# A change to a kernel

A Trainium2 kernel in raw Bass. Each change is traced through the code before it is run; then its result is given, and at the end why.

## The inputs

From the reference program:

~~~python
kernel_name = 'mk_vit_tower_cls_d2_tok_img512_r4_6244b1'
~~~

The reference program's inputs, by name, type and shape:

~~~text
x: float32 [32, 3, 64, 64]
cls_tok: float32 [1, 1, 128]
L0_tok_W: float32 [128, 768]
L0_tok_b: float32 [128]
L0_attn_wq: complex64 [8, 16, 16]
L0_attn_wk: complex64 [8, 16, 16]
L0_attn_wv: complex64 [8, 16, 16]
L0_attn_w1: complex64 [128, 128]
L0_attn_w2: complex64 [128, 128]
L0_attn_gn_scale: float32 [128]
L0_attn_gn_bias: float32 [128]
L0_ffn_gate_w: float32 [8, 128]
L0_ffn_gate_b: float32 [8]
L0_ffn_sw1: float32 [2, 512, 128]
L0_ffn_sb1: float32 [2, 512]
L0_ffn_sw2: float32 [2, 128, 512]
L0_ffn_sb2: float32 [2, 128]
L0_ffn_rw1: float32 [8, 512, 128]
L0_ffn_rb1: float32 [8, 512]
L0_ffn_rw2: float32 [8, 128, 512]
L0_ffn_rb2: float32 [8, 128]
L1_attn_w_qkv: float32 [128, 1536]
L1_attn_b_qkv: float32 [1536]
L1_attn_th1: float32 [8, 8]
L1_attn_th2: float32 [8, 8]
L1_attn_w_out: float32 [512, 128]
L1_attn_b_out: float32 [128]
L1_ffn_Wg: float32 [128, 32]
L1_ffn_W1: float32 [32, 128, 128]
L1_ffn_b1: float32 [32, 128]
L1_ffn_W2: float32 [32, 128, 128]
L1_ffn_b2: float32 [32, 128]
~~~

## The kernel

This version passes the check below. Parts that the changes do not touch are left out, as marked.

~~~python
from contextlib import ExitStack
import numpy as np
import concourse.bass as bass
from concourse import mybir
F32 = mybir.dt.float32
I32 = mybir.dt.int32
U32 = mybir.dt.uint32
ALU = mybir.AluOpType
ACT = mybir.ActivationFunctionType
AX = mybir.AxisListType
B, S, D = 32, 17, 128
T = B * S
IMGS = 7
GT = IMGS * S
G = -(-T // GT)
KC = 6
H, E16 = 8, 16
EA, FF, FC = 10, 512, 4
NS = 2
ER = EA - NS
DH = 64
HALF = T // 2
HC = 4
EM = 32
CAP = int(np.ceil(1.25 * 2 * T / EM))
EPS = 1e-5
RSQRT_SEED = 0x5F3759DF
def rows(g):
    return min(GT, T - g * GT)
def cols(g):
    return slice(g * GT, g * GT + rows(g))
def build(nc, dram, out):
    with ExitStack() as ctx:
        def sb(name, shape, dt=F32):
            return ctx.enter_context(nc.sbuf_tensor(name, shape, dt))
        def sem(name):
            return ctx.enter_context(nc.semaphore(name))
        ps = ctx.enter_context(nc.psum_tensor("ps", [128, 8, 512], F32))
        patchesT = sb("patchesT", [128, KC, T])
        patch_w = sb("patch_w", [128, KC, D])
        embed_ind = sb("embed_ind", [2, GT])
        embed_rows = sb("embed_rows", [2, D])
        ident = sb("ident", [128, 128])
        w_proj = sb("w_proj", [128, 6, 128])
        w_vg = sb("w_vg", [128, 3 * D])
        w_ret_out = sb("w_ret_out", [128, D])
        gn_scale = sb("gn_scale", [GT, D])
        gn_bias = sb("gn_bias", [GT, D])
        sign = sb("sign", [128, 1])
        decay = sb("decay", [GT, 4, 2, GT])
        gate_w = sb("gate_w", [128, ER])
        gate_b = sb("gate_b", [GT, ER])
        iota = sb("iota", [GT, EM])
# ... lines 54 to 65 left out
        block_scaled = sb("block_scaled", [GT, GT])
        router_w = sb("router_w", [128, EM])
        before = sb("before", [GT, GT])
        ones = sb("ones", [GT, GT])
        moe_b1 = sb("moe_b1", [128, EM])
        moe_b2 = sb("moe_b2", [EM, D])
        w1_slot = [sb(f"w1_slot{s}", [128, FF]) for s in range(2)]
        w2_slot = [sb(f"w2_slot{s}", [128, FC, D]) for s in range(2)]
        m1_slot = [sb(f"m1_slot{s}", [128, D]) for s in range(4)]
        m2_slot = [sb(f"m2_slot{s}", [128, D]) for s in range(4)]
        h = sb("h", [GT, G, D])
        xn = sb("xn", [GT, G, D])
        xT = sb("xT", [128, T])
        bn = sb("bn", [GT, G, 6])
        mv = sb("mv", [GT, G, 2])
        ln_var = sb("ln_var", [GT, G])
        ln_tmp = sb("ln_tmp", [GT, G])
        ln_rstd = sb("ln_rstd", [GT, G])
        kT = sb("kT", [128, 2, T])
        qab = sb("qab", [128, 4, T])
        vg = sb("vg", [GT, G, 3 * D])
        sd = sb("sd", [GT, 2, 4, 2, 2, GT])
        y = sb("y", [GT, G, D])
        yc = sb("yc", [GT, G, D])
        gate = sb("gate", [GT, G, D])
        gate_s = sb("gate_s", [GT, G, D])
        gate_o = sb("gate_o", [GT, G, D])
        gn_sum = sb("gn_sum", [GT, G * H])
        gn_tmp = sb("gn_tmp", [GT, G * H])
        gn_rstd = sb("gn_rstd", [GT, G * H])
        zT = sb("zT", [128, T])
        hT = sb("hT", [128, 2, FC, T])
        probs = sb("probs", [GT, G, EM])
        picked = sb("picked", [GT, G, EM])
        onehot = sb("onehot", [GT, G, EM])
# ... lines 101 to 103 left out
        r_max = sb("r_max", [GT, G])
        r_sum = sb("r_sum", [GT, G])
        weight = sb("weight", [GT, G, EM])
        weight0 = sb("weight0", [GT, G, EA])
        weightT = sb("weightT", [EM, T])
        fallback = sb("fallback", [GT, G])
        kept = sb("kept", [GT, G])
# ... lines 111 to 116 left out
        pT = sb("pT", [HC * S, 2, 2, GT])
        aoT = sb("aoT", [128, 2, 4, GT])
        ymoe = sb("ymoe", [GT, G, D])
        qT = qab
        k1T = hT[:, 0]
        v1 = patchesT[0:GT].rearrange("p c t -> p (c t)")[:, 0:G * H * DH].rearrange(
            "p (g f) -> p g f", g=G)
        sd_flat = sd[:, :].rearrange("p a b c d n -> p (a b c d n)")
        dots_m = sd_flat[:, 0:16 * GT].rearrange("p (a e c n) -> p a e c n", a=2, e=2, c=4)
        attnX = sd_flat[:, 16 * GT:32 * GT].rearrange("p (a e c n) -> p a e c n", a=2, e=2, c=4)
        rT = hT[:, 1]
        small = ["patches", "patch_w", "embed_ind", "embed_rows", "ident", "w_proj", "w_vg", "w_ret_out",
                 "gn_scale", "gn_bias", "sign", "decay", "gate_w", "gate_b", "iota", "b1_cols", "b2_rows",
                 "w_qkv", "b_qk", "b_v", "th1", "th2", "sel_m", "sel_hm", "w_out", "b_out", "block",
                 "block_scaled", "router_w", "before", "ones", "moe_b1", "moe_b2"]
        loaded = {n: sem("ld_" + n) for n in small}
        w1_loaded = [sem(f"w1_loaded{s}") for s in range(2)]
        w2_loaded = [sem(f"w2_loaded{s}") for s in range(2)]
        m_loaded = [sem(f"m_loaded{s}") for s in range(4)]
        zeroed = sem("zeroed")
        dve_step = sem("dve_step")
        embed_done = sem("embed_done")
        xn_ready = sem("xn_ready")
# ... lines 140 to 157 left out
        ret_done = sem("ret_done")
# ... lines 159 to 161 left out
        weight_ready = sem("weight_ready")
        w_turned = sem("w_turned")
        wT_ready = sem("wT_ready")
# ... lines 165 to 186 left out
        hadd = sem("hadd")
        picked_ready = sem("picked_ready")
        rank_done = sem("rank_done")
        mup_done = sem("mup_done")
        mhid_ready = sem("mhid_ready")
        mdown_done = sem("mdown_done")
        mdown_used = sem("mdown_used")
        result_ready = sem("result_ready")
        stored = sem("stored")
        blk = ctx.enter_context(nc.Block())
        def here(eng, *names):
            for n in names:
                eng.wait_ge(loaded[n], 16)
        def halves(ap):
            return ap.rearrange("p (a n) -> p a n", a=2)
        @blk.sync
        def _(sp):
            def load(name, dst, src):
                sp.dma_start(dst, src).then_inc(loaded[name], 16)
            load("patch_w", patch_w[:], dram["patch_w"])
            load("patches", patchesT[:], dram["patchesT"])
            load("ident", ident[:], dram["ident"])
            load("w_proj", w_proj[:], dram["w_proj"])
            load("w_vg", w_vg[:], dram["w_vg"])
            load("decay", decay[:], dram["decay"])
            load("w_ret_out", w_ret_out[:], dram["w_ret_out"])
            for s in range(2):
                sp.dma_start(w1_slot[s][:], dram["w1"][:, s, :]).then_inc(w1_loaded[s], 16)
                sp.dma_start(w2_slot[s][:], dram["w2"][:, s]).then_inc(w2_loaded[s], 16)
            load("w_qkv", w_qkv[:], dram["w_qkv"])
            load("w_out", w_out[:], dram["w_out"])
            for s in range(4):
                sp.dma_start(m1_slot[s][:], dram["m1"][:, s, :]).then_inc(m_loaded[s], 16)
                sp.dma_start(m2_slot[s][:], dram["m2"][:, s, :]).then_inc(m_loaded[s], 16)
            with sp.Fori(0, (EA - 2) // 2) as k:
                for s in range(2):
                    sp.wait_ge(up_done, k * (2 * FC) + FC * (s + 1))
                    sp.dma_start(w1_slot[s][:], dram["w1"][:, bass.ds(k * 2 + (2 + s), 1), :].rearrange(
                        "p a f -> p (a f)")).then_inc(w1_loaded[s], 16)
                    sp.wait_ge(down_done, k * (2 * G) + G * (s + 2))
                    sp.dma_start(w2_slot[s][:], dram["w2"][:, bass.ds(k * 2 + (2 + s), 1)].rearrange(
                        "p a c f -> p (a c) f")).then_inc(w2_loaded[s], 16)
            with sp.Fori(0, (EM - 4) // 4) as k:
                for s in range(4):
                    sp.wait_ge(mdown_done, k * (4 * G) + G * (s + 2))
                    sp.dma_start(m1_slot[s][:], dram["m1"][:, bass.ds(k * 4 + (4 + s), 1), :].rearrange(
                        "p a f -> p (a f)")).then_inc(m_loaded[s], 16)
                    sp.dma_start(m2_slot[s][:], dram["m2"][:, bass.ds(k * 4 + (4 + s), 1), :].rearrange(
                        "p a f -> p (a f)")).then_inc(m_loaded[s], 16)
            for g in range(G):
                sp.wait_ge(result_ready, g + 1)
                sp.dma_start(out[g * GT:g * GT + rows(g), :], ymoe[0:rows(g), g, :]).then_inc(stored, 16)
            sp.wait_ge(stored, 16 * G)
        @blk.gpsimd
        def _(pool):
            def load(name, dst, src):
                pool.dma_start(dst, src).then_inc(loaded[name], 16)
            nc.gpsimd.memset(h[:, G - 1, :], 0.0)
            nc.gpsimd.memset(vg[:, G - 1, :], 0.0)
            nc.gpsimd.memset(y[:, G - 1, :], 0.0)
            nc.gpsimd.memset(probs[:], 0.0)
            nc.gpsimd.memset(weight0[:], 1.0).then_inc(zeroed, 1)
            load("embed_rows", embed_rows[:], dram["embed_rows"])
            load("embed_ind", embed_ind[:], dram["embed_ind"])
            load("sign", sign[:], dram["sign"])
            load("gn_scale", gn_scale[:], dram["gn_scale"].partition_broadcast(GT))
            load("gn_bias", gn_bias[:], dram["gn_bias"].partition_broadcast(GT))
            load("gate_w", gate_w[:], dram["gate_w"])
            load("gate_b", gate_b[:], dram["gate_b"].partition_broadcast(GT))
            load("iota", iota[:], dram["iota"])
            load("b1_cols", b1_cols[:], dram["b1_cols"])
            load("b2_rows", b2_rows[:], dram["b2_rows"])
            load("th1", th1[:], dram["th1"].partition_broadcast(GT))
            load("th2", th2[:], dram["th2"])
            load("sel_m", sel_m[:], dram["sel_m"])
            load("sel_hm", sel_hm[:], dram["sel_hm"])
            load("b_qk", b_qk[:], dram["b_qk"])
            load("b_v", b_v[:], dram["b_v"].partition_broadcast(GT))
            load("b_out", b_out[:], dram["b_out"].partition_broadcast(GT))
            load("block", block[:], dram["block"])
            load("block_scaled", block_scaled[:], dram["block_scaled"])
            load("router_w", router_w[:], dram["router_w"])
            load("before", before[:], dram["before"])
            load("ones", ones[:], dram["ones"])
            load("moe_b1", moe_b1[:], dram["moe_b1"])
            load("moe_b2", moe_b2[:], dram["moe_b2"])
            pool.wait_ge(gexp_ready, 1)
            nc.gpsimd.tensor_scalar(gate[:], gate[:], 1.0, None, ALU.add).then_inc(gexp1_ready, 1)
            pool.wait_ge(grecip_ready, 1)
            nc.gpsimd.tensor_tensor(gate[:], gate[:], vg[:, :, 2 * D:3 * D], ALU.mult).then_inc(pool_step, 1)
            pool.wait_ge(pool_step, 1)
            here(pool, "gn_scale", "gn_bias")
            nc.gpsimd.tensor_tensor(gate_s[:], gate[:], gn_scale[:].unsqueeze(1).to_broadcast([GT, G, D]),
                                    ALU.mult).then_inc(gates_ready, 1)
            nc.gpsimd.tensor_tensor(gate_o[:], gate[:], gn_bias[:].unsqueeze(1).to_broadcast([GT, G, D]),
                                    ALU.mult).then_inc(gates_ready, 1)
            here(pool, "th1", "th2", "sel_m", "sel_hm")
            nc.gpsimd.tensor_tensor(mix_w[:].rearrange("p h g m -> p (h g) m"),
                                    th1[:].unsqueeze(2).to_broadcast([GT, H * H, S]),
                                    sel_m[:].unsqueeze(1).to_broadcast([GT, H * H, S]),
                                    ALU.mult).then_inc(mixw_ready, 1)
            nc.gpsimd.tensor_tensor(expand_w[:].rearrange("p c h n -> p (c h) n"),
                                    th2[:].rearrange("p c h -> p (c h)").unsqueeze(2).to_broadcast([HC * S, 2 * H, GT]),
                                    sel_hm[:].unsqueeze(1).to_broadcast([HC * S, 2 * H, GT]),
                                    ALU.mult).then_inc(mixw_ready, 1)
        @blk.scalar
        def _(act):
            def turn_out(layer):
                for g in range(G):
                    act.wait_ge(xn_turned, layer * G + g + 1)
                    nc.scalar.copy(xT[:, cols(g)], ps[:, 5 + g % 2, 0:rows(g)]).then_inc(xT_ready, 1)
            turn_out(0)
            here(act, "sign")
# ... lines 300 to 325 left out
            def gelu(e, parity, first=False):
                for c in range(FC):
                    act.wait_ge(up_done, e * FC + (c + 1))
                    nc.scalar.activation(halves(hT[:, parity, c, :]), ps[:, 2 * (c % 2):2 * (c % 2) + 2, 0:HALF],
                                         ACT.Gelu, bias=b1_cols[:, bass.ds(e * FC + c, 1)]).then_inc(hid_ready, 1)
# ... lines 331 to 346 left out
            for i in range(G + 2):
# ... lines 348 to 359 left out
                if i < G:
                    n = rows(i)
                    act.wait_ge(mix_read, i + 1)
                    nc.scalar.activation(sm_e[0:n, i % 2], sm_e[0:n, i % 2], ACT.Exp).then_inc(sme_ready, 1)
            turn_out(3)
            act.wait_ge(shifted, 2)
            nc.scalar.activation(probs[:], probs[:], ACT.Exp).then_inc(exp_ready, 1)
            def relu(e, parity):
                act.wait_ge(mup_done, e + 1)
                nc.scalar.activation(halves(rT[:, parity, :]), ps[:, 2 * parity:2 * parity + 2, 0:HALF], ACT.Relu,
                                     bias=moe_b1[:, bass.ds(e, 1)]).then_inc(mhid_ready, 1)
            here(act, "moe_b1")
            relu(0, 0)
            for g in range(G):
                act.wait_ge(w_turned, G + g + 1)
                nc.scalar.copy(weightT[0:EM, cols(g)], ps[0:EM, 5 + g % 2, 0:rows(g)]).then_inc(wT_ready, 1)
            with act.Fori(0, (EM - 4) // 4) as k:
                for s in range(1, 5):
                    relu(k * 4 + s, s % 2)
            for e in range(EM - 3, EM):
                relu(e, e % 2)
        @blk.vector
        def _(dve):
            steps = [0]
            def step(ins):
                steps[0] += 1
                ins.then_inc(dve_step, 1)
                dve.wait_ge(dve_step, steps[0])
            def rsqrt(out_, var, tmp):
                step(nc.vector.tensor_scalar(out_.bitcast(I32), var.bitcast(I32), -0.5, float(RSQRT_SEED),
                                             ALU.mult, ALU.add))
                for _ in range(3):
                    step(nc.vector.tensor_tensor(tmp, out_, out_, ALU.mult))
                    step(nc.vector.scalar_tensor_tensor(tmp, tmp, -0.5, var, ALU.mult, ALU.mult))
                    step(nc.vector.scalar_tensor_tensor(out_, tmp, 1.5, out_, ALU.add, ALU.mult))
# ... lines 395 to 564 left out
            step(nc.vector.tensor_tensor(probs[:], probs[:], r_sum[:].unsqueeze(2).to_broadcast([GT, G, EM]),
                                         ALU.mult))
            dve.wait_ge(rank_done, 1)
            nc.vector.scalar_tensor_tensor(weight[:, 0:G - 1, :].rearrange("p g e -> p (g e)"),
                                           ps[0:GT, 5, 0:(G - 1) * EM], float(CAP),
                                           picked[:, 0:G - 1, :].rearrange("p g e -> p (g e)"),
                                           ALU.is_lt, ALU.mult)
            nc.vector.tensor_copy(weight[:, G - 1, :], picked[:, G - 1, :])
            step(nc.vector.tensor_copy(r_max[:], r_sum[:]))
            step(nc.vector.scalar_tensor_tensor(weight[0:n, G - 1, :], ps[0:n, 5, (G - 1) * EM:G * EM],
                                                float(CAP), picked[0:n, G - 1, :], ALU.is_lt, ALU.mult))
            nc.vector.tensor_tensor(weight[:], weight[:], probs[:], ALU.mult).then_inc(weight_ready, 1)
            dve.wait_ge(weight_ready, 2)
            step(nc.vector.tensor_reduce(r_max[:], weight[:], AX.X, ALU.add))
            nc.vector.tensor_scalar(fallback[:], r_max[:], 1e-12, None, ALU.is_le)
            step(nc.vector.tensor_scalar(kept[:], r_max[:], 1e-12, None, ALU.is_gt))
            for g in range(G):
                n = rows(g)
                dve.wait_ge(mdown_done, g + 1)
                nc.vector.tensor_copy(ymoe[0:n, g, :], ps[0:n, 4 + 3 * (g % 2), 0:D]).then_inc(mdown_used, 1)
            with dve.Fori(0, EM // 2) as k:
                for s in range(2):
                    for g in range(G):
                        n = rows(g)
                        dve.wait_ge(mdown_done, k * (2 * G) + (G * (s + 1) + g + 1))
                        dve.wait_ge(mdown_used, k * (2 * G) + (G * s + g + 1))
                        nc.vector.scalar_tensor_tensor(
                            ymoe[0:n, g, :], ps[0:n, 4 + 3 * ((s + 1 + g) % 2), 0:D],
                            weight[0:n, g, bass.ds(k * 2 + s, 1)], ymoe[0:n, g, :],
                            ALU.mult, ALU.add).then_inc(mdown_used, 1)
            dve.wait_ge(mdown_used, G * (EM + 1))
            for g in range(G):
                n = rows(g)
                last = nc.vector.scalar_tensor_tensor(h[0:n, g, :], xn[0:n, g, :], fallback[0:n, g:g + 1],
                                                      h[0:n, g, :], ALU.mult, ALU.add)
            step(last)
            for g in range(G):
                n = rows(g)
                nc.vector.scalar_tensor_tensor(ymoe[0:n, g, :], ymoe[0:n, g, :], kept[0:n, g:g + 1],
                                               h[0:n, g, :], ALU.mult, ALU.add).then_inc(result_ready, 1)
        @blk.tensor
        def _(pe):
            def mm(out_, lhsT, rhs, first=True, last=True):
                return nc.tensor.matmul(out_, lhsT, rhs, start=first, stop=last)
            def turn(ready, base, src, turned, evacuated):
                for g in range(G):
                    n = rows(g)
                    pe.wait_ge(ready, base[g])
                    if g >= 2:
                        pe.wait_ge(evacuated[0], evacuated[1] + g - 1)
                    nc.tensor.transpose(ps[0:src.shape[2], 5 + g % 2, 0:n], src[0:n, g, :],
                                        ident[0:n, 0:n]).then_inc(turned, 1)
            def turn_tokens(layer):
                turn(xn_ready, [layer * G + g + 1 for g in range(G)], xn, xn_turned, (xT_ready, layer * G))
# ... lines 619 to 680 left out
            def up(e, slot, w_use, peeled_first=False):
                pe.wait_ge(w1_loaded[slot], w_use)
                for c in range(FC):
                    if not (peeled_first and c < 2):
                        pe.wait_ge(hid_ready, e * FC + (c - 1))
                    for a in range(2):
                        last = mm(ps[:, 2 * (c % 2) + a, 0:HALF], w1_slot[slot][:, c * 128:(c + 1) * 128],
                                  xT[:, a * HALF:(a + 1) * HALF])
                    last.then_inc(up_done, 1)
# ... lines 690 to 699 left out
            def biases(src, n_e, rows_, nth, done, used):
                turn(weight_ready, [nth] * G, src, w_turned, (wT_ready, (nth - 1) * G))
                for g in range(G):
                    n = rows(g)
                    pe.wait_ge(wT_ready, (nth - 1) * G + g + 1)
                    if g >= 2:
                        pe.wait_ge(used, g - 1)
                    mm(ps[0:n, 4 + 3 * (g % 2), 0:D], weightT[0:n_e, cols(g)], rows_[:]).then_inc(done, 1)
# ... lines 708 to 784 left out
            def project(g):
                n = rows(g)
                pe.wait_ge(ao_ready, g + 1)
                if g >= 1:
                    pe.wait_ge(hadd, g)
                for c in range(4):
                    last = mm(ps[0:n, 6, 0:D], aoT[:, g % 2, c, 0:n], w_out[:, c, :], c == 0, c == 3)
                last.then_inc(proj1_done, 1)
# ... lines 793 to 808 left out
            for g in range(G):
                last = mm(ps[0:rows(g), 7, g * EM:(g + 1) * EM], xT[:, cols(g)], router_w[:])
            last.then_inc(logits_done, 1)
            def mup(e, slot, w_use, parity, peeled_first=False):
                pe.wait_ge(m_loaded[slot], w_use)
                if not peeled_first:
                    pe.wait_ge(mhid_ready, e - 1)
                for a in range(2):
                    last = mm(ps[:, 2 * parity + a, 0:HALF], m1_slot[slot][:], xT[:, a * HALF:(a + 1) * HALF])
                last.then_inc(mup_done, 1)
            def mdown(e, slot, parity):
                pe.wait_ge(mhid_ready, e + 1)
                for g in range(G):
                    n = rows(g)
                    pe.wait_ge(mdown_used, e * G + (G + g - 1))
                    mm(ps[0:n, 4 + 3 * ((parity + 1 + g) % 2), 0:D], rT[:, parity, cols(g)],
                       m2_slot[slot][:]).then_inc(mdown_done, 1)
            mup(0, 0, 32, 0, True)
            pe.wait_ge(picked_ready, 1)
            for g in range(G):
                n = rows(g)
                for f in range(g):
                    mm(ps[0:n, 5, g * EM:(g + 1) * EM], ones[:, 0:n], picked[:, f, :], f == 0, False)
                last = mm(ps[0:n, 5, g * EM:(g + 1) * EM], before[0:n, 0:n], picked[0:n, g, :], g == 0, True)
            last.then_inc(rank_done, 1)
            biases(weight, EM, moe_b2, 2, mdown_done, mdown_used)
            for e in range(1, 4):
                mup(e, e, 32, e % 2, e < 2)
                mdown(e - 1, e - 1, (e - 1) % 2)
            with pe.Fori(0, (EM - 4) // 4) as k:
                for s in range(4):
                    mup(k * 4 + (4 + s), s, k * 32 + 64, s % 2)
                    mdown(k * 4 + (3 + s), (s - 1) % 4, (s - 1) % 2)
            mdown(EM - 1, (EM - 1) % 4, (EM - 1) % 2)
def lay_out(i):
    f = np.float32
    a = {}
# ... lines 846 to 854 left out
    def parts(w):
        return w.view(f).reshape(*w.shape, 2)
# ... lines 857 to 873 left out
    at = np.arange(GT)
# ... lines 875 to 898 left out
    a["router_w"] = i["L1_ffn_Wg"]
    a["before"] = (at[:, None] < at[None, :]).astype(f)
    a["ones"] = np.ones((GT, GT), f)
    a["m1"] = i["L1_ffn_W1"].transpose(1, 0, 2)
    a["m2"] = i["L1_ffn_W2"].transpose(1, 0, 2)
    a["moe_b1"] = i["L1_ffn_b1"].T
    a["moe_b2"] = i["L1_ffn_b2"]
    return {k: np.ascontiguousarray(v) for k, v in a.items()}
def kernel(**inputs):
# ... lines 908 to 911 left out
    dram = {k: nc.dram_tensor("in_" + k, v.shape, mybir.dt.from_np(v.dtype), kind="ExternalInput").ap()
            for k, v in arrays.items()}
    out = nc.dram_tensor("out_h", (T, D), F32, kind="ExternalOutput").ap()
# ... lines 915 to 918 left out
~~~

## The check

Each version is built for the chip and then run in the instruction-level simulator with its race detector on. The run must end, and the outputs must be finite and agree with the reference within bounds. A version can fail by a data race, a semaphore race, a deadlock, NaN or inf, wrong values, a read of memory that it has not written, or a refusal by the build. The simulator fills memory that was never written with NaN and refuses most reads of bytes that still belong to an earlier tile.

## Change 1, to the kernel above

~~~diff
--- before.py
+++ after.py
@@ -1,10 +1,13 @@
 from contextlib import ExitStack
+import ml_dtypes
 import numpy as np
 import concourse.bass as bass
 from concourse import mybir
 F32 = mybir.dt.float32
 I32 = mybir.dt.int32
 U32 = mybir.dt.uint32
+F32R = mybir.dt.float32r
+BF16 = mybir.dt.bfloat16
 ALU = mybir.AluOpType
 ACT = mybir.ActivationFunctionType
 AX = mybir.AxisListType
@@ -23,6 +26,12 @@
 HC = 4
 EM = 32
 CAP = int(np.ceil(1.25 * 2 * T / EM))
+SLOTS = CAP + CAP % 2
+CHUNK = 8
+QS = EM // CHUNK
+CW = CHUNK * SLOTS
+PAIR = 2 * SLOTS
+FAR = 64
 EPS = 1e-5
 RSQRT_SEED = 0x5F3759DF
 def rows(g):
@@ -33,21 +42,12 @@
     with ExitStack() as ctx:
         def sb(name, shape, dt=F32):
             return ctx.enter_context(nc.sbuf_tensor(name, shape, dt))
+        def sb_in(scope, name, shape, dt=F32):
+            return scope.enter_context(nc.sbuf_tensor(name, shape, dt))
         def sem(name):
             return ctx.enter_context(nc.semaphore(name))
         ps = ctx.enter_context(nc.psum_tensor("ps", [128, 8, 512], F32))
-        patchesT = sb("patchesT", [128, KC, T])
-        patch_w = sb("patch_w", [128, KC, D])
-        embed_ind = sb("embed_ind", [2, GT])
-        embed_rows = sb("embed_rows", [2, D])
         ident = sb("ident", [128, 128])
-        w_proj = sb("w_proj", [128, 6, 128])
-        w_vg = sb("w_vg", [128, 3 * D])
-        w_ret_out = sb("w_ret_out", [128, D])
-        gn_scale = sb("gn_scale", [GT, D])
-        gn_bias = sb("gn_bias", [GT, D])
-        sign = sb("sign", [128, 1])
-        decay = sb("decay", [GT, 4, 2, GT])
         gate_w = sb("gate_w", [128, ER])
         gate_b = sb("gate_b", [GT, ER])
         iota = sb("iota", [GT, EM])
@@ -67,12 +67,13 @@
         router_w = sb("router_w", [128, EM])
         before = sb("before", [GT, GT])
         ones = sb("ones", [GT, GT])
+        slot_row = sb("slot_row", [GT, SLOTS])
+        slot_col = sb("slot_col", [PAIR, 1])
+        pair_sel = sb("pair_sel", [EM, EM // 2, PAIR], BF16)
+        own_row = sb("own_row", [2 * CHUNK, CHUNK])
+        ones_r = sb("ones_r", [2 * CHUNK, 128], F32R)
         moe_b1 = sb("moe_b1", [128, EM])
         moe_b2 = sb("moe_b2", [EM, D])
-        w1_slot = [sb(f"w1_slot{s}", [128, FF]) for s in range(2)]
-        w2_slot = [sb(f"w2_slot{s}", [128, FC, D]) for s in range(2)]
-        m1_slot = [sb(f"m1_slot{s}", [128, D]) for s in range(4)]
-        m2_slot = [sb(f"m2_slot{s}", [128, D]) for s in range(4)]
         h = sb("h", [GT, G, D])
         xn = sb("xn", [GT, G, D])
         xT = sb("xT", [128, T])
@@ -81,20 +82,6 @@
         ln_var = sb("ln_var", [GT, G])
         ln_tmp = sb("ln_tmp", [GT, G])
         ln_rstd = sb("ln_rstd", [GT, G])
-        kT = sb("kT", [128, 2, T])
-        qab = sb("qab", [128, 4, T])
-        vg = sb("vg", [GT, G, 3 * D])
-        sd = sb("sd", [GT, 2, 4, 2, 2, GT])
-        y = sb("y", [GT, G, D])
-        yc = sb("yc", [GT, G, D])
-        gate = sb("gate", [GT, G, D])
-        gate_s = sb("gate_s", [GT, G, D])
-        gate_o = sb("gate_o", [GT, G, D])
-        gn_sum = sb("gn_sum", [GT, G * H])
-        gn_tmp = sb("gn_tmp", [GT, G * H])
-        gn_rstd = sb("gn_rstd", [GT, G * H])
-        zT = sb("zT", [128, T])
-        hT = sb("hT", [128, 2, FC, T])
         probs = sb("probs", [GT, G, EM])
         picked = sb("picked", [GT, G, EM])
         onehot = sb("onehot", [GT, G, EM])
@@ -117,22 +104,65 @@
         pT = sb("pT", [HC * S, 2, 2, GT])
         aoT = sb("aoT", [128, 2, 4, GT])
         ymoe = sb("ymoe", [GT, G, D])
-        qT = qab
-        k1T = hT[:, 0]
-        v1 = patchesT[0:GT].rearrange("p c t -> p (c t)")[:, 0:G * H * DH].rearrange(
-            "p (g f) -> p g f", g=G)
-        sd_flat = sd[:, :].rearrange("p a b c d n -> p (a b c d n)")
-        dots_m = sd_flat[:, 0:16 * GT].rearrange("p (a e c n) -> p a e c n", a=2, e=2, c=4)
-        attnX = sd_flat[:, 16 * GT:32 * GT].rearrange("p (a e c n) -> p a e c n", a=2, e=2, c=4)
-        rT = hT[:, 1]
+        slots = sb("slots", [GT, G, EM])
+        with ExitStack() as experts0:
+            w1_slot = [sb_in(experts0, f"w1_slot{s}", [128, FF]) for s in range(2)]
+            w2_slot = [sb_in(experts0, f"w2_slot{s}", [128, FC, D]) for s in range(2)]
+            hT = sb_in(experts0, "hT", [128, 2, FC, T])
+        slotT = sb("slotT", [EM, T], BF16)
+        x_hi = sb("x_hi", [GT, G, D], F32R)
+        x_lo = sb("x_lo", [GT, G, D], F32R)
+        buf = sb("buf", [128, 2, CW])
+        pre = sb("pre", [128, CW])
+        wrow = sb("wrow", [2 * CHUNK, 2, CW], F32R)
+        back = sb("back", [PAIR, 8, T], F32R)
+        yT = sb("yT", [128, T])
+        w_hl = sb("w_hl", [GT, G * QS, 2 * CHUNK], F32R)
+        with ExitStack() as retention:
+            patchesT = sb_in(retention, "patchesT", [128, KC, T])
+            patch_w = sb_in(retention, "patch_w", [128, KC, D])
+            w_proj = sb_in(retention, "w_proj", [128, 6, 128])
+            w_vg = sb_in(retention, "w_vg", [128, 3 * D])
+            w_ret_out = sb_in(retention, "w_ret_out", [128, D])
+            gn_scale = sb_in(retention, "gn_scale", [GT, D])
+            gn_bias = sb_in(retention, "gn_bias", [GT, D])
+            decay = sb_in(retention, "decay", [GT, 4, 2, GT])
+            kT = sb_in(retention, "kT", [128, 2, T])
+            qab = sb_in(retention, "qab", [128, 4, T])
+            vg = sb_in(retention, "vg", [GT, G, 3 * D])
+            sd = sb_in(retention, "sd", [GT, 2, 4, 2, 2, GT])
+            y = sb_in(retention, "y", [GT, G, D])
+            yc = sb_in(retention, "yc", [GT, G, D])
+            gate = sb_in(retention, "gate", [GT, G, D])
+            gate_s = sb_in(retention, "gate_s", [GT, G, D])
+            gate_o = sb_in(retention, "gate_o", [GT, G, D])
+            gn_sum = sb_in(retention, "gn_sum", [GT, G * H])
+            gn_tmp = sb_in(retention, "gn_tmp", [GT, G * H])
+            gn_rstd = sb_in(retention, "gn_rstd", [GT, G * H])
+            zT = sb_in(retention, "zT", [128, T])
+            sign = sb_in(retention, "sign", [128, 1])
+            embed_ind = sb_in(retention, "embed_ind", [2, GT])
+            embed_rows = sb_in(retention, "embed_rows", [2, D])
+        m1 = sb("m1", [128, EM, D])
+        m2 = sb("m2", [128, EM, D])
+        with ExitStack() as attention1:
+            qT = sb_in(attention1, "qT", [128, 4, T])
+            k1T = sb_in(attention1, "k1T", [128, 4, T])
+            v1 = sb_in(attention1, "v1", [GT, G, H * DH])
+            dots_m = sb_in(attention1, "dots_m", [GT, 2, 2, 4, GT])
+            attnX = sb_in(attention1, "attnX", [GT, 2, 2, 4, GT])
+        disp = sb("disp", [GT, 2, G, CW], F32R)
+        mhid = sb("mhid", [128, QS, CHUNK // 2, 3 * SLOTS])
+        o_hi = sb("o_hi", [PAIR, QS, 4 * D], F32R)
+        o_lo = sb("o_lo", [PAIR, QS, 4 * D], F32R)
         small = ["patches", "patch_w", "embed_ind", "embed_rows", "ident", "w_proj", "w_vg", "w_ret_out",
                  "gn_scale", "gn_bias", "sign", "decay", "gate_w", "gate_b", "iota", "b1_cols", "b2_rows",
                  "w_qkv", "b_qk", "b_v", "th1", "th2", "sel_m", "sel_hm", "w_out", "b_out", "block",
-                 "block_scaled", "router_w", "before", "ones", "moe_b1", "moe_b2"]
+                 "block_scaled", "router_w", "before", "ones", "moe_b1", "moe_b2",
+                 "slot_row", "slot_col", "pair_sel", "own_row", "m1", "m2"]
         loaded = {n: sem("ld_" + n) for n in small}
         w1_loaded = [sem(f"w1_loaded{s}") for s in range(2)]
         w2_loaded = [sem(f"w2_loaded{s}") for s in range(2)]
-        m_loaded = [sem(f"m_loaded{s}") for s in range(4)]
         zeroed = sem("zeroed")
         dve_step = sem("dve_step")
         embed_done = sem("embed_done")
@@ -187,10 +217,26 @@
         hadd = sem("hadd")
         picked_ready = sem("picked_ready")
         rank_done = sem("rank_done")
+        slots_ready = sem("slots_ready")
+        gaps_zero = sem("gaps_zero")
+        x_split = sem("x_split")
+        w_split = sem("w_split")
+        onehot_ready = sem("onehot_ready")
+        gather_done = sem("gather_done")
+        buf_ready = sem("buf_ready")
+        wrow_done = sem("wrow_done")
+        wrow_ready = sem("wrow_ready")
+        wcast_done = sem("wcast_done")
         mup_done = sem("mup_done")
         mhid_ready = sem("mhid_ready")
         mdown_done = sem("mdown_done")
-        mdown_used = sem("mdown_used")
+        mout_hi = sem("mout_hi")
+        mout_lo = sem("mout_lo")
+        spread_done = sem("spread_done")
+        back_ready = sem("back_ready")
+        combined = sem("combined")
+        yT_ready = sem("yT_ready")
+        y_turned = sem("y_turned")
         result_ready = sem("result_ready")
         stored = sem("stored")
         blk = ctx.enter_context(nc.Block())
@@ -215,9 +261,6 @@
                 sp.dma_start(w2_slot[s][:], dram["w2"][:, s]).then_inc(w2_loaded[s], 16)
             load("w_qkv", w_qkv[:], dram["w_qkv"])
             load("w_out", w_out[:], dram["w_out"])
-            for s in range(4):
-                sp.dma_start(m1_slot[s][:], dram["m1"][:, s, :]).then_inc(m_loaded[s], 16)
-                sp.dma_start(m2_slot[s][:], dram["m2"][:, s, :]).then_inc(m_loaded[s], 16)
             with sp.Fori(0, (EA - 2) // 2) as k:
                 for s in range(2):
                     sp.wait_ge(up_done, k * (2 * FC) + FC * (s + 1))
@@ -226,13 +269,9 @@
                     sp.wait_ge(down_done, k * (2 * G) + G * (s + 2))
                     sp.dma_start(w2_slot[s][:], dram["w2"][:, bass.ds(k * 2 + (2 + s), 1)].rearrange(
                         "p a c f -> p (a c) f")).then_inc(w2_loaded[s], 16)
-            with sp.Fori(0, (EM - 4) // 4) as k:
-                for s in range(4):
-                    sp.wait_ge(mdown_done, k * (4 * G) + G * (s + 2))
-                    sp.dma_start(m1_slot[s][:], dram["m1"][:, bass.ds(k * 4 + (4 + s), 1), :].rearrange(
-                        "p a f -> p (a f)")).then_inc(m_loaded[s], 16)
-                    sp.dma_start(m2_slot[s][:], dram["m2"][:, bass.ds(k * 4 + (4 + s), 1), :].rearrange(
-                        "p a f -> p (a f)")).then_inc(m_loaded[s], 16)
+            sp.wait_ge(ret_done, G)
+            load("m1", m1[:], dram["m1"])
+            load("m2", m2[:], dram["m2"])
             for g in range(G):
                 sp.wait_ge(result_ready, g + 1)
                 sp.dma_start(out[g * GT:g * GT + rows(g), :], ymoe[0:rows(g), g, :]).then_inc(stored, 16)
@@ -245,6 +284,9 @@
             nc.gpsimd.memset(vg[:, G - 1, :], 0.0)
             nc.gpsimd.memset(y[:, G - 1, :], 0.0)
             nc.gpsimd.memset(probs[:], 0.0)
+            nc.gpsimd.memset(slots[:], 0.0)
+            nc.gpsimd.memset(onehot[:], 0.0)
+            nc.gpsimd.memset(ones_r[:].bitcast(F32), 1.0)
             nc.gpsimd.memset(weight0[:], 1.0).then_inc(zeroed, 1)
             load("embed_rows", embed_rows[:], dram["embed_rows"])
             load("embed_ind", embed_ind[:], dram["embed_ind"])
@@ -270,6 +312,9 @@
             load("ones", ones[:], dram["ones"])
             load("moe_b1", moe_b1[:], dram["moe_b1"])
             load("moe_b2", moe_b2[:], dram["moe_b2"])
+            for name, tile in (("slot_row", slot_row), ("slot_col", slot_col), ("pair_sel", pair_sel),
+                               ("own_row", own_row)):
+                load(name, tile[:], dram[name])
             pool.wait_ge(gexp_ready, 1)
             nc.gpsimd.tensor_scalar(gate[:], gate[:], 1.0, None, ALU.add).then_inc(gexp1_ready, 1)
             pool.wait_ge(grecip_ready, 1)
@@ -289,6 +334,10 @@
                                     th2[:].rearrange("p c h -> p (c h)").unsqueeze(2).to_broadcast([HC * S, 2 * H, GT]),
                                     sel_hm[:].unsqueeze(1).to_broadcast([HC * S, 2 * H, GT]),
                                     ALU.mult).then_inc(mixw_ready, 1)
+            pool.wait_ge(xn_ready, 4 * G)
+            nc.gpsimd.memset(mhid[:], 0.0).then_inc(gaps_zero, 1)
+            pool.wait_ge(x_split, 1)
+            nc.gpsimd.tensor_tensor(x_lo[:], xn[:], x_hi[:].bitcast(F32), ALU.subtract).then_inc(x_split, 1)
         @blk.scalar
         def _(act):
             def turn_out(layer):
@@ -362,22 +411,25 @@
                     act.wait_ge(mix_read, i + 1)
                     nc.scalar.activation(sm_e[0:n, i % 2], sm_e[0:n, i % 2], ACT.Exp).then_inc(sme_ready, 1)
             turn_out(3)
+            nc.scalar.copy(x_hi[:], xn[:]).then_inc(x_split, 1)
             act.wait_ge(shifted, 2)
             nc.scalar.activation(probs[:], probs[:], ACT.Exp).then_inc(exp_ready, 1)
-            def relu(e, parity):
-                act.wait_ge(mup_done, e + 1)
-                nc.scalar.activation(halves(rT[:, parity, :]), ps[:, 2 * parity:2 * parity + 2, 0:HALF], ACT.Relu,
-                                     bias=moe_b1[:, bass.ds(e, 1)]).then_inc(mhid_ready, 1)
-            here(act, "moe_b1")
-            relu(0, 0)
             for g in range(G):
                 act.wait_ge(w_turned, G + g + 1)
+                nc.scalar.copy(slotT[:, cols(g)], ps[0:EM, 5 + g % 2, 0:rows(g)]).then_inc(wT_ready, 1)
+            for g in range(G):
+                act.wait_ge(w_turned, 2 * G + g + 1)
                 nc.scalar.copy(weightT[0:EM, cols(g)], ps[0:EM, 5 + g % 2, 0:rows(g)]).then_inc(wT_ready, 1)
-            with act.Fori(0, (EM - 4) // 4) as k:
-                for s in range(1, 5):
-                    relu(k * 4 + s, s % 2)
-            for e in range(EM - 3, EM):
-                relu(e, e % 2)
+            for i in range(QS + 2):
+                if i < QS:
+                    act.wait_ge(gather_done, i + 1)
+                    nc.scalar.copy(buf[:, i % 2, :], ps[:, 0, 0:CW]).then_inc(buf_ready, 1)
+                if i >= 2:
+                    q = i - 2
+                    act.wait_ge(mdown_done, q + 1)
+                    nc.scalar.copy(o_hi[:, q], ps[0:PAIR, 3, :]).then_inc(mout_hi, 1)
+            act.wait_ge(combined, QS)
+            nc.scalar.copy(halves(yT[:]), ps[:, 6:8, 0:HALF]).then_inc(yT_ready, 1)
         @blk.vector
         def _(dve):
             steps = [0]
@@ -565,53 +617,103 @@
             step(nc.vector.tensor_tensor(probs[:], probs[:], r_sum[:].unsqueeze(2).to_broadcast([GT, G, EM]),
                                          ALU.mult))
             dve.wait_ge(rank_done, 1)
-            nc.vector.scalar_tensor_tensor(weight[:, 0:G - 1, :].rearrange("p g e -> p (g e)"),
-                                           ps[0:GT, 5, 0:(G - 1) * EM], float(CAP),
-                                           picked[:, 0:G - 1, :].rearrange("p g e -> p (g e)"),
-                                           ALU.is_lt, ALU.mult)
-            nc.vector.tensor_copy(weight[:, G - 1, :], picked[:, G - 1, :])
-            step(nc.vector.tensor_copy(r_max[:], r_sum[:]))
-            step(nc.vector.scalar_tensor_tensor(weight[0:n, G - 1, :], ps[0:n, 5, (G - 1) * EM:G * EM],
-                                                float(CAP), picked[0:n, G - 1, :], ALU.is_lt, ALU.mult))
-            nc.vector.tensor_tensor(weight[:], weight[:], probs[:], ALU.mult).then_inc(weight_ready, 1)
+            spans = [(GT, slice(0, G - 1), (G - 1) * EM), (n, slice(G - 1, G), EM)]
+            for rws, gs, width in spans:
+                at = gs.start * EM
+                last = nc.vector.scalar_tensor_tensor(
+                    onehot[0:rws, gs].rearrange("p g e -> p (g e)"), ps[0:rws, 5, at:at + width], float(CAP),
+                    picked[0:rws, gs].rearrange("p g e -> p (g e)"), ALU.is_lt, ALU.mult)
+            step(last)
+            for rws, gs, width in spans:
+                at = gs.start * EM
+                last = nc.vector.scalar_tensor_tensor(
+                    slots[0:rws, gs].rearrange("p g e -> p (g e)"), ps[0:rws, 5, at:at + width], float(FAR),
+                    onehot[0:rws, gs].rearrange("p g e -> p (g e)"), ALU.subtract, ALU.mult)
+            last.then_inc(slots_ready, 1)
+            nc.vector.tensor_tensor(weight[:], onehot[:], probs[:], ALU.mult).then_inc(weight_ready, 1)
+            here(dve, "slot_row", "slot_col", "own_row", "moe_b1")
+            def onehots(q):
+                if q >= 2:
+                    dve.wait_ge(wrow_done, q - 1)
+                for g in range(G):
+                    m = rows(g)
+                    last_ = nc.vector.tensor_tensor(
+                        disp[0:m, q % 2, g].rearrange("p (e c) -> p e c", e=CHUNK),
+                        slots[0:m, g, q * CHUNK:(q + 1) * CHUNK].unsqueeze(2).to_broadcast([m, CHUNK, SLOTS]),
+                        slot_row[0:m].unsqueeze(1).to_broadcast([m, CHUNK, SLOTS]), ALU.is_equal)
+                last_.then_inc(onehot_ready, 1)
+            dve.wait_ge(slots_ready, 1)
+            onehots(0)
             dve.wait_ge(weight_ready, 2)
+            w_q = weight[:].rearrange("p g (q e) -> p (g q) e", q=QS)
+            step(nc.vector.tensor_copy(w_hl[:, :, 0:CHUNK], w_q))
+            nc.vector.tensor_tensor(w_hl[:, :, CHUNK:2 * CHUNK], w_q, w_hl[:, :, 0:CHUNK].bitcast(F32),
+                                    ALU.subtract).then_inc(w_split, 1)
             step(nc.vector.tensor_reduce(r_max[:], weight[:], AX.X, ALU.add))
             nc.vector.tensor_scalar(fallback[:], r_max[:], 1e-12, None, ALU.is_le)
             step(nc.vector.tensor_scalar(kept[:], r_max[:], 1e-12, None, ALU.is_gt))
             for g in range(G):
-                n = rows(g)
-                dve.wait_ge(mdown_done, g + 1)
-                nc.vector.tensor_copy(ymoe[0:n, g, :], ps[0:n, 4 + 3 * (g % 2), 0:D]).then_inc(mdown_used, 1)
-            with dve.Fori(0, EM // 2) as k:
-                for s in range(2):
-                    for g in range(G):
-                        n = rows(g)
-                        dve.wait_ge(mdown_done, k * (2 * G) + (G * (s + 1) + g + 1))
-                        dve.wait_ge(mdown_used, k * (2 * G) + (G * s + g + 1))
-                        nc.vector.scalar_tensor_tensor(
-                            ymoe[0:n, g, :], ps[0:n, 4 + 3 * ((s + 1 + g) % 2), 0:D],
-                            weight[0:n, g, bass.ds(k * 2 + s, 1)], ymoe[0:n, g, :],
-                            ALU.mult, ALU.add).then_inc(mdown_used, 1)
-            dve.wait_ge(mdown_used, G * (EM + 1))
-            for g in range(G):
-                n = rows(g)
-                last = nc.vector.scalar_tensor_tensor(h[0:n, g, :], xn[0:n, g, :], fallback[0:n, g:g + 1],
-                                                      h[0:n, g, :], ALU.mult, ALU.add)
+                last = nc.vector.scalar_tensor_tensor(h[:, g, :], xn[:, g, :], fallback[:, g:g + 1],
+                                                      h[:, g, :], ALU.mult, ALU.add)
             step(last)
-            for g in range(G):
-                n = rows(g)
-                nc.vector.scalar_tensor_tensor(ymoe[0:n, g, :], ymoe[0:n, g, :], kept[0:n, g:g + 1],
+            def backs(p):
+                dve.wait_ge(spread_done, p + 1)
+                if p >= 8:
+                    dve.wait_ge(combined, (p - 4) // 4)
+                nc.vector.tensor_scalar(halves(back[:, p % 8, :]), ps[0:PAIR, 4:6, 0:HALF],
+                                        slot_col[:, 0:1], None, ALU.is_equal).then_inc(back_ready, 1)
+            dve.wait_ge(gaps_zero, 1)
+            for i in range(QS + 2):
+                if i + 1 < QS:
+                    onehots(i + 1)
+                if 0 <= i - 1 < QS:
+                    q = i - 1
+                    dve.wait_ge(mup_done, q + 1)
+                    step(nc.vector.tensor_tensor(
+                        pre[:].rearrange("p (e c) -> p e c", e=CHUNK),
+                        ps[:, 1, 0:CW].rearrange("p (e c) -> p e c", e=CHUNK),
+                        moe_b1[:, q * CHUNK:(q + 1) * CHUNK].unsqueeze(2).to_broadcast([128, CHUNK, SLOTS]),
+                        ALU.add))
+                    step(nc.vector.tensor_scalar(pre[:], pre[:], 0.0, None, ALU.max))
+                    dve.wait_ge(wcast_done, q + 1)
+                    for half in range(2):
+                        last = nc.vector.tensor_tensor(
+                            mhid[:, q, :, 2 * half * SLOTS:(2 * half + 1) * SLOTS],
+                            ps[:, 2, 0:CW].rearrange("p (e c) -> p e c", e=CHUNK)[:, half::2],
+                            pre[:].rearrange("p (e c) -> p e c", e=CHUNK)[:, half::2], ALU.mult)
+                    last.then_inc(mhid_ready, 1)
+                    backs(4 * q)
+                    backs(4 * q + 1)
+                if i < QS:
+                    dve.wait_ge(wrow_done, i + 1)
+                    nc.vector.tensor_tensor(
+                        wrow[:, i % 2].rearrange("p (e c) -> p e c", e=CHUNK),
+                        ps[0:2 * CHUNK, 2, 0:CW].rearrange("p (e c) -> p e c", e=CHUNK),
+                        own_row[:].unsqueeze(2).to_broadcast([2 * CHUNK, CHUNK, SLOTS]),
+                        ALU.mult).then_inc(wrow_ready, 1)
+                if 0 <= i - 1 < QS:
+                    backs(4 * i - 2)
+                    backs(4 * i - 1)
+                if i >= 2:
+                    q = i - 2
+                    dve.wait_ge(mout_hi, q + 1)
+                    nc.vector.tensor_tensor(o_lo[:, q], ps[0:PAIR, 3, :], o_hi[:, q].bitcast(F32),
+                                            ALU.subtract).then_inc(mout_lo, 1)
+            for g in range(G):
+                n = rows(g)
+                dve.wait_ge(y_turned, g + 1)
+                nc.vector.scalar_tensor_tensor(ymoe[0:n, g, :], ps[0:n, g, 0:D], kept[0:n, g:g + 1],
                                                h[0:n, g, :], ALU.mult, ALU.add).then_inc(result_ready, 1)
         @blk.tensor
         def _(pe):
             def mm(out_, lhsT, rhs, first=True, last=True):
                 return nc.tensor.matmul(out_, lhsT, rhs, start=first, stop=last)
-            def turn(ready, base, src, turned, evacuated):
+            def turn(ready, base, src, turned, evacuated, after=False):
                 for g in range(G):
                     n = rows(g)
                     pe.wait_ge(ready, base[g])
-                    if g >= 2:
-                        pe.wait_ge(evacuated[0], evacuated[1] + g - 1)
+                    if g >= 2 or after:
+                        pe.wait_ge(evacuated[0], evacuated[1] + max(g - 1, 0))
                     nc.tensor.transpose(ps[0:src.shape[2], 5 + g % 2, 0:n], src[0:n, g, :],
                                         ident[0:n, 0:n]).then_inc(turned, 1)
             def turn_tokens(layer):
@@ -809,21 +911,6 @@
             for g in range(G):
                 last = mm(ps[0:rows(g), 7, g * EM:(g + 1) * EM], xT[:, cols(g)], router_w[:])
             last.then_inc(logits_done, 1)
-            def mup(e, slot, w_use, parity, peeled_first=False):
-                pe.wait_ge(m_loaded[slot], w_use)
-                if not peeled_first:
-                    pe.wait_ge(mhid_ready, e - 1)
-                for a in range(2):
-                    last = mm(ps[:, 2 * parity + a, 0:HALF], m1_slot[slot][:], xT[:, a * HALF:(a + 1) * HALF])
-                last.then_inc(mup_done, 1)
-            def mdown(e, slot, parity):
-                pe.wait_ge(mhid_ready, e + 1)
-                for g in range(G):
-                    n = rows(g)
-                    pe.wait_ge(mdown_used, e * G + (G + g - 1))
-                    mm(ps[0:n, 4 + 3 * ((parity + 1 + g) % 2), 0:D], rT[:, parity, cols(g)],
-                       m2_slot[slot][:]).then_inc(mdown_done, 1)
-            mup(0, 0, 32, 0, True)
             pe.wait_ge(picked_ready, 1)
             for g in range(G):
                 n = rows(g)
@@ -831,15 +918,89 @@
                     mm(ps[0:n, 5, g * EM:(g + 1) * EM], ones[:, 0:n], picked[:, f, :], f == 0, False)
                 last = mm(ps[0:n, 5, g * EM:(g + 1) * EM], before[0:n, 0:n], picked[0:n, g, :], g == 0, True)
             last.then_inc(rank_done, 1)
-            biases(weight, EM, moe_b2, 2, mdown_done, mdown_used)
-            for e in range(1, 4):
-                mup(e, e, 32, e % 2, e < 2)
-                mdown(e - 1, e - 1, (e - 1) % 2)
-            with pe.Fori(0, (EM - 4) // 4) as k:
-                for s in range(4):
-                    mup(k * 4 + (4 + s), s, k * 32 + 64, s % 2)
-                    mdown(k * 4 + (3 + s), (s - 1) % 4, (s - 1) % 2)
-            mdown(EM - 1, (EM - 1) % 4, (EM - 1) % 2)
+            turn(slots_ready, [1] * G, slots, w_turned, (wT_ready, G))
+            turn(weight_ready, [2] * G, weight, w_turned, (wT_ready, 2 * G), True)
+            here(pe, "m1", "m2", "pair_sel")
+            pe.wait_ge(w_split, 1)
+            pe.wait_ge(x_split, 2)
+            def gather(q):
+                pe.wait_ge(onehot_ready, q + 1)
+                if q >= 1:
+                    pe.wait_ge(buf_ready, q)
+                for g in range(G):
+                    n = rows(g)
+                    for part in (x_hi, x_lo):
+                        last = mm(ps[:, 0, 0:CW], part[0:n, g, :], disp[0:n, q % 2, g, :],
+                                  g == 0 and part is x_hi, g == G - 1 and part is x_lo)
+                last.then_inc(gather_done, 1)
+            def weight_rows(q):
+                if q >= 1:
+                    pe.wait_ge(mhid_ready, q)
+                for g in range(G):
+                    n = rows(g)
+                    last = mm(ps[0:2 * CHUNK, 2, 0:CW], w_hl[0:n, g * QS + q, :], disp[0:n, q % 2, g, :],
+                              g == 0, g == G - 1)
+                last.then_inc(wrow_done, 1)
+            def moe_up(q):
+                pe.wait_ge(buf_ready, q + 1)
+                if q >= 1:
+                    pe.wait_ge(mhid_ready, q)
+                for e in range(CHUNK):
+                    last = mm(ps[:, 1, e * SLOTS:(e + 1) * SLOTS], m1[:, q * CHUNK + e, :],
+                              buf[:, q % 2, e * SLOTS:(e + 1) * SLOTS])
+                last.then_inc(mup_done, 1)
+            def weight_cast(q):
+                pe.wait_ge(wrow_ready, q + 1)
+                mm(ps[:, 2, 0:CW], ones_r[:], wrow[:, q % 2, :]).then_inc(wcast_done, 1)
+            def moe_down(q):
+                pe.wait_ge(mhid_ready, q + 1)
+                if q >= 1:
+                    pe.wait_ge(mout_lo, q)
+                for p in range(CHUNK // 2):
+                    for half in range(2):
+                        last = mm(ps[0:PAIR, 3, p * D:(p + 1) * D],
+                                  mhid[:, q, p, half * SLOTS:half * SLOTS + PAIR],
+                                  m2[:, q * CHUNK + 2 * p + half, :], half == 0, half == 1)
+                last.then_inc(mdown_done, 1)
+            def spread(p):
+                if p >= 1:
+                    pe.wait_ge(back_ready, p)
+                for a in range(2):
+                    last = mm(ps[0:PAIR, 4 + a, 0:HALF], pair_sel[:, p, :], slotT[:, a * HALF:(a + 1) * HALF])
+                last.then_inc(spread_done, 1)
+            def combine(q):
+                pe.wait_ge(mout_lo, q + 1)
+                pe.wait_ge(back_ready, 4 * q + 4)
+                for p in range(4):
+                    for part in (o_hi, o_lo):
+                        for a in range(2):
+                            last = mm(ps[:, 6 + a, 0:HALF], part[:, q, p * D:(p + 1) * D],
+                                      back[:, (4 * q + p) % 8, a * HALF:(a + 1) * HALF], False,
+                                      q == QS - 1 and p == 3 and part is o_lo)
+                last.then_inc(combined, 1)
+            pe.wait_ge(wT_ready, 3 * G)
+            for a in range(2):
+                mm(ps[:, 6 + a, 0:HALF], moe_b2[:], weightT[0:EM, a * HALF:(a + 1) * HALF], True, False)
+            for i in range(QS + 3):
+                if i < QS:
+                    gather(i)
+                if i >= 3:
+                    combine(i - 3)
+                if 0 <= i - 1 < QS:
+                    moe_up(i - 1)
+                    weight_cast(i - 1)
+                    spread(4 * i - 4)
+                    spread(4 * i - 3)
+                if i < QS:
+                    weight_rows(i)
+                if 0 <= i - 1 < QS:
+                    spread(4 * i - 2)
+                    spread(4 * i - 1)
+                if 0 <= i - 2 < QS:
+                    moe_down(i - 2)
+            pe.wait_ge(yT_ready, 1)
+            for g in range(G):
+                nc.tensor.transpose(ps[0:rows(g), g, 0:D], yT[:, cols(g)], ident[:]).then_inc(y_turned, 1)
 def lay_out(i):
     f = np.float32
     a = {}
@@ -899,6 +1060,12 @@
     a["router_w"] = i["L1_ffn_Wg"]
     a["before"] = (at[:, None] < at[None, :]).astype(f)
     a["ones"] = np.ones((GT, GT), f)
+    c = np.arange(SLOTS, dtype=f) - FAR
+    a["slot_row"] = np.broadcast_to(c, (GT, SLOTS))
+    a["slot_col"] = np.tile(c, 2)[:, None]
+    a["pair_sel"] = (np.arange(EM)[:, None, None] == 2 * np.arange(EM // 2)[:, None] +
+                     np.arange(PAIR) // SLOTS).astype(ml_dtypes.bfloat16)
+    a["own_row"] = np.tile(np.eye(CHUNK, dtype=f), (2, 1))
     a["m1"] = i["L1_ffn_W1"].transpose(1, 0, 2)
     a["m2"] = i["L1_ffn_W2"].transpose(1, 0, 2)
     a["moe_b1"] = i["L1_ffn_b1"].T
~~~

### Trace

1. The diff, hunk by hunk.
 - Constants: CAP=43, SLOTS=44, CW=352, PAIR=88, QS=4, FAR=64.
 - Allocation: scopes `experts0`, `retention` and `attention1` close early. Later tensors may reuse those bytes: `slotT`…`w_hl`, then `m1`/`m2`, then `disp`, `mhid`, `o_hi`, `o_lo`. `qT`, `k1T`, `v1`, `dots_m` and `attnX` become tensors.
 - Semaphores: `mdown_used` and `m_loaded` go; seventeen named ones are added, and six `ld_` ones through `small`.
 - Sync: `m1`/`m2` load whole after `ret_done` G.
 - Pool: memsets of `slots`, `onehot`, `ones_r`, `mhid`; `x_lo`; five small loads.
 - ACT: `x_hi`, `slotT`, `buf`, `o_hi`, `yT`. The `relu` calls go.
 - DVE: `slots`, `disp`, `w_hl`, `mhid`, `wrow`, `back`, `o_lo`, final result.
 - PE: gather on bank 0, up on 1, weight rows and cast on 2, down on 3, spread on 4–5, combine on 6–7.
 - `lay_out`: five constant arrays.

2. Reused bytes. `experts0` takes 4096+4096+17408=25600 bytes. The tensors after it take 1088+2560+2560+2816+1408+2816+17408+2176+1280=34112. Does `retention` alias live expert buffers? It starts after 34112, so no. `x_hi` is written after `turn_out(3)`, when layer 0's experts have finished and their sums have passed through the later layernorms.

3. `m1`+`m2` take 32768 bytes. That covers `patchesT` (13056), `patch_w`, `w_proj`, `w_vg`, `w_ret_out`, `gn_scale`, `gn_bias`, `decay`, `kT` (to 30432) and the front of `qab`. Is anything there read after `ret_done` reaches 5? The increments are in omitted lines. The sync queue also has to pass its Fori loop on `up_done` and `down_done`, and those experts come after retention. Old `v1` in `patchesT` and old `qT` in `qab` would have been hit, but both are now separate tensors placed after `m2`. Nothing printed contradicts the order.

4. `attention1` runs from 32768 to 32768+8704+8704+10240+7616+7616=75648. `mhid` lies inside it at 46848–55296. Can the Pool memset hit live attention data? `pool.wait_ge(xn_ready, 4 * G)` asks for 20, the last group of the fourth layernorm, which follows the attention projections. Then `gaps_zero` precedes the DVE writes. `disp` is written after `rank_done`. The aliases are ordered as far as the printed lines reach. Shapes match the old views: `k1T` [128,4,T], `v1` [119,5,512]. Space growth is small against the old layout, and the full total cannot be formed.

5. Slots. `onehot=(rank<43)*picked`, followed by `step(last)`. Then `slots=(rank-64)*onehot`. A kept token gets -64…-22 and any other gets 0. `slot_row` is -64…-21, so 0 never matches. The spans are columns 0:128 on 119 rows and 128:160 on 68 rows. Pool zeroes padding rows of `slots`. `onehot` is also touched in omitted `top2`. Its padding reaches `weight` padding, which no matmul or transpose reads, since both take `0:n`. Padding of `h` is zeroed and never stored. How `layernorm` fills `xn` padding is left out; `x_hi` copies it, but the gather reads `part[0:n, g, :]`.

6. Transposes. `slots` waits `slots_ready` 1, which fires after the last DVE read of bank 5. g=2 waits `wT_ready` 5+1, so group 0 has been evacuated. `weight` uses `after=True`: g=0 and g=1 wait 10, g=2 waits 11. ACT produces 5 `slotT` copies and then 5 `weightT` copies at `w_turned` 6…10 and 11…15. The bias matmuls on banks 6–7 wait for 15. `start=True` clears the bits of each whole bank over all four quadrants, and every `combine` uses False over the same 128 partitions. The Trainium skill's PSUM page gives exactly that accumulate rule.

7. Loop i=0. PE: gather(0) needs `onehot_ready` 1, already given; weight_rows(0). DVE: onehots(1), then `wrow_done` 1, then wrow 0. ACT: buf 0.

8. i=1. PE: gather(1) needs `buf_ready` 1; moe_up(0); cast(0) needs `wrow_ready` 1; spread 0; spread 1 needs `back_ready` 1; weight_rows(1) needs `mhid_ready` 1; spreads 2 and 3 need 2 and 3. DVE: onehots(2) needs `wrow_done` 1; then mhid 0, backs 0 and 1, `wrow_done` 2, wrow 1, backs 2 and 3. Does DVE wait for a spread that PE issues behind something DVE owes? backs(1) needs only spread 1, and weight_rows(1) needs the mhid already produced. No cycle. Rewriting `disp[0]` waits for weight_rows(0), which follows gather(0); the skill's TensorE page says matmuls complete in program order.

9. i=2 and i=3. PE in i=2 does gather(2), up(1), cast(1), spreads 4–5, rows(2), spreads 6–7 and down(0). ACT writes buf[0] after `gather_done` 3, and gather(2) follows moe_up(0), so the old buf is free. ACT then makes o_hi 0, and DVE makes o_lo 0 at the end of i=2. PE in i=3 runs gather(3), then combine(0) with `mout_lo` 1 and `back_ready` 4. backs(8) waits `combined` (8-4)//4=1, and that combine precedes spread 8. wrow(2) reuses half 0 after `wrow_done` 3, which follows cast(0).

10. Tail. i=4: combine(1) needs `mout_lo` 2, from DVE i=3 through mdown 2 and ACT. backs(12) needs `combined` 2, satisfied. down(2) needs `mout_lo` 2. i=5: combine(2) needs 3; down(3) needs 3, and DVE gave o_lo 2 in its i=4. i=6: combine(3) needs `mout_lo` 4 and `back_ready` 16. ACT then waits `combined` 4, and PE waits `yT_ready` 1. Counts agree and no circular wait appears.

11. Bank collisions. Bank 0: gather waits `buf_ready`. Bank 1: up waits `mhid_ready`. Bank 2: cast waits `wrow_ready`, rows wait `mhid_ready`. Bank 3: DVE reads after `mout_hi`, and PE rewrites after `mout_lo`. Banks 4–5: every spread waits for the previous back. The final transposes use banks 0–4, all released by `buf_ready` 4, `mhid_ready` 4, `mout_lo` 4 and `back_ready` 16. The first entry to banks 0–3 follows the old mup's lack of waits; its prior readers sit in omitted lines, but PE has since waited `picked_ready`, which lies behind layer 3 and so behind attention.

12. Arithmetic. mhid row 132: half 0 at 0:44, half 1 at 88:132, zeros between. The lhsT windows 0:88 and 44:132 place each expert at its own 44 output partitions. `pair_sel` picks expert 2p+j//44; bf16 holds -64…0 exactly. `own_row` keeps the diagonal of hi and lo rows, and the ones matmul sums 16 rows to 128 partitions. Empty slots get weight 0, cancelling relu(b1). `weightT` times `moe_b2` adds the bias. hi/lo splits cover x, w and o, so float32r rounding costs little.

13. Legality. Pool touches no PSUM. DVE instructions with PSUM have one PSUM tensor input, and all operands start at partition 0. Outputs fit a bank: 352, 272 and 512 columns. `slotT` is a bf16 write into SBUF. Operand pairs match: F32R with F32R, bf16 with bf16, F32 with F32. Is the `ones_r` memset through `bitcast(F32)` acceptable as an F32R operand? The value 1.0 is exact, but the Trainium skill does not say whether a builder check minds. First reads: `moe_b1`, `slot_row`, `slot_col` and `own_row` are waited on DVE; `m1`, `m2` and `pair_sel` on PE. The `moe_b2` wait is not printed, and its earlier use was in the same queue position or later than the hidden waits.

14. Weighing. No fault was found. The riskiest access is the whole `m1` load over retention's buffers, closed by `sp.wait_ge(ret_done, G)` behind the experts' Fori. Next is `mhid` over attention data, closed by `xn_ready` 4*G. What remains is hidden lines and the F32R builder rules. The forecast is a pass.

Verdict before the run: it passes the check (chance of passing: 82 in 100).

### Result

The version passed the check.

## Why change 1 passed

A near version deadlocked:

~~~text
DeadlockException: Deadlock detected!
simulate(): machine quiescent with 37 timeline(s) still parked — deadlock:
  core 0 I-110: parked on SemWait { wait: SyncWait { sync_type: semaphore, id: 217, ant_name: Some("result_ready"), wait_mode: sem_ge_imm, wait_value: Some(1), wait_reg: None }, receive_overhead_ns: 0 }
  core 0 I-1115: parked on SemWait { wait: SyncWait { sync_type: semaphore, id: 204, ant_name: Some("wrow_done"), wait_mode: sem_ge_imm, wait_value: Some(2), wait_reg: None }, receive_overhead_ns: 7 }
[cut]
~~~

From that version to this one:

~~~diff
--- before.py
+++ after.py
@@ -429,5 +429,5 @@
                     act.wait_ge(mdown_done, q + 1)
                     nc.scalar.copy(o_hi[:, q], ps[0:PAIR, 3, :]).then_inc(mout_hi, 1)
-            act.wait_ge(combined, 1)
+            act.wait_ge(combined, QS)
             nc.scalar.copy(halves(yT[:]), ps[:, 6:8, 0:HALF]).then_inc(yT_ready, 1)
         @blk.vector
@@ -657,15 +657,14 @@
                                                       h[:, g, :], ALU.mult, ALU.add)
             step(last)
+            def backs(p):
+                dve.wait_ge(spread_done, p + 1)
+                if p >= 8:
+                    dve.wait_ge(combined, (p - 4) // 4)
+                nc.vector.tensor_scalar(halves(back[:, p % 8, :]), ps[0:PAIR, 4:6, 0:HALF],
+                                        slot_col[:, 0:1], None, ALU.is_equal).then_inc(back_ready, 1)
             dve.wait_ge(gaps_zero, 1)
             for i in range(QS + 2):
                 if i + 1 < QS:
                     onehots(i + 1)
-                if i < QS:
-                    dve.wait_ge(wrow_done, i + 1)
-                    nc.vector.tensor_tensor(
-                        wrow[:, i % 2].rearrange("p (e c) -> p e c", e=CHUNK),
-                        ps[0:2 * CHUNK, 2, 0:CW].rearrange("p (e c) -> p e c", e=CHUNK),
-                        own_row[:].unsqueeze(2).to_broadcast([2 * CHUNK, CHUNK, SLOTS]),
-                        ALU.mult).then_inc(wrow_ready, 1)
                 if 0 <= i - 1 < QS:
                     q = i - 1
@@ -684,10 +683,16 @@
                             pre[:].rearrange("p (e c) -> p e c", e=CHUNK)[:, half::2], ALU.mult)
                     last.then_inc(mhid_ready, 1)
-                    for p in range(4 * q, 4 * q + 4):
-                        dve.wait_ge(spread_done, p + 1)
-                        if p >= 8:
-                            dve.wait_ge(combined, (p - 4) // 4)
-                        nc.vector.tensor_scalar(halves(back[:, p % 8, :]), ps[0:PAIR, 4:6, 0:HALF],
-                                                slot_col[:, 0:1], None, ALU.is_equal).then_inc(back_ready, 1)
+                    backs(4 * q)
+                    backs(4 * q + 1)
+                if i < QS:
+                    dve.wait_ge(wrow_done, i + 1)
+                    nc.vector.tensor_tensor(
+                        wrow[:, i % 2].rearrange("p (e c) -> p e c", e=CHUNK),
+                        ps[0:2 * CHUNK, 2, 0:CW].rearrange("p (e c) -> p e c", e=CHUNK),
+                        own_row[:].unsqueeze(2).to_broadcast([2 * CHUNK, CHUNK, SLOTS]),
+                        ALU.mult).then_inc(wrow_ready, 1)
+                if 0 <= i - 1 < QS:
+                    backs(4 * i - 2)
+                    backs(4 * i - 1)
                 if i >= 2:
                     q = i - 2
~~~

The easiest place to break is the DVE order inside the QS loop. On PE, `weight_rows(q)` first runs `pe.wait_ge(mhid_ready, q)`, because it overwrites bank 2, which the `mhid` products still read. So `wrow_done` 2 cannot come before `mhid_ready` 1.

In the passing version DVE at i=1 writes `mhid` chunk 0 with `last.then_inc(mhid_ready, 1)`, then `backs(0)` and `backs(1)`. Only then does it run `dve.wait_ge(wrow_done, i + 1)`, with value 2. The two backs need only spreads 0 and 1, which PE issues ahead of `weight_rows(1)`. `backs(2)` and `backs(3)` follow the `wrow` product and match spreads 2 and 3.

The near version put the `wrow` block first. DVE waited for `wrow_done` 2 before making `mhid_ready` 1, and PE needed that value before `weight_rows(1)`. The message shows the wait on `wrow_done` with `wait_value: Some(2)`, and the store parked on `result_ready` 1. PE's half of the cycle comes from the code, since the rest of the message is cut.

The deciding rule comes from the code: each engine's stream stops at its wait. The near version also had `act.wait_ge(combined, 1)`, which would let ACT read banks 6 and 7 before the last sums. That is not run, because the deadlock came first.

The trace in hindsight. The forecast was right. Step 8 decided it: `weight_rows(1)` needs `mhid_ready` 1, and DVE supplies that before its wait for `wrow_done` 2. Step 10 also names the final wait for `combined` 4. Step 1 miscounts twice: the Pool loop adds four small loads and `lay_out` adds four arrays (`slot_row`, `slot_col`, `pair_sel` and `own_row`), not five. No later step uses that count. Steps 3, 4, 5, 11 and 13 rest partly on left-out lines: the `ret_done` increments, the layernorm and attention ends, the `top2` writes, and the `moe_b2` wait. The pass settles for the simulator the reuse of retention and attention bytes and the builder's acceptance of the `ones_r` memset through `bitcast(F32)`. It settles nothing about the chip.

To carry over. When a pipelined loop shares one PSUM bank between two products, list each engine's waits and increments in issue order for the second trip, and check that no engine waits for a value whose producer waits on something later in that same engine's stream.
